# A change to a kernel

A Trainium2 kernel in raw Bass. Each change is traced through the code before it is run; then its result is given, and at the end why.

## The inputs

From the reference program:

~~~python
kernel_name = 'mk_macaron_d1_jaxref_r4_9d5a06'
~~~

The reference program's inputs, by name, type and shape:

~~~text
L0_attn_x: float32 [4, 1024, 256]
L0_attn_lnq_s: float32 [256]
L0_attn_lnq_b: float32 [256]
L0_attn_Wq: float32 [256, 1024]
L0_attn_bq: float32 [1024]
L0_attn_lnk_s: float32 [256]
L0_attn_lnk_b: float32 [256]
L0_attn_Wk: float32 [256, 1024]
L0_attn_bk: float32 [1024]
L0_attn_lnv_s: float32 [256]
L0_attn_lnv_b: float32 [256]
L0_attn_Wv: float32 [256, 1024]
L0_attn_bv: float32 [1024]
L0_attn_Wo: float32 [1024, 256]
L0_attn_bo: float32 [256]
L0_attn_lnm_s: float32 [256]
L0_attn_lnm_b: float32 [256]
L0_attn_W1: float32 [256, 512]
L0_attn_b1: float32 [512]
L0_attn_W2: float32 [512, 256]
L0_attn_b2: float32 [256]
L0_ffn_gate_W: float32 [256, 8]
L0_ffn_W1: float32 [8, 256, 128]
L0_ffn_b1: float32 [8, 128]
L0_ffn_W2: float32 [8, 128, 256]
L0_ffn_b2: float32 [8, 256]
L0_ffn_Ws1: float32 [256, 128]
L0_ffn_bs1: float32 [128]
L0_ffn_Ws2: float32 [128, 256]
L0_ffn_bs2: float32 [256]
L0_ffn_route_scale: float32 []
~~~

## The kernel

This version passes the check below. Parts that the changes do not touch are left out, as marked.

~~~python
from contextlib import ExitStack
import numpy as np
import concourse.bass as bass
from concourse import mybir
F32 = mybir.dt.float32
F32R = mybir.dt.float32r
U32 = mybir.dt.uint32
ALU = mybir.AluOpType
ACT = mybir.ActivationFunctionType
AX = mybir.AxisListType
P = 128
B, S, D = 4, 1024, 256
TOK = B * S
H, HD = 16, 64
AHD = H * HD
E, HID = 8, 128
NE = E + 1
MH = 2 * D
DC = D // P
BT = 512
NT = BT // P
NB = TOK // BT
# ... lines 23 to 42 left out
class Rooms:
    def __init__(self):
        self.small = Room(0, 3)
        self.loads = Room(3, 22)
        self.xin = Room(25, 8)
        self.second = Room(33, 24)
        self.first = Room(57, 48)
        self.wide = Room(105, 64)
        self.rows = Room(169, 16)
        self.tail = Room(185, 20)
        self.kept = Room(205, 2)
# ... lines 54 to 56 left out
        self.kept = {}
# ... lines 58 to 62 left out
    def sb(self, name, shape, dt=F32, room=None):
        if room is not None:
            return self.nc.alloc_sbuf_tensor_at(f"{self.tag}_{name}", shape, dt, offset=room.take(shape))
        return self.ctx.enter_context(self.nc.sbuf_tensor(f"{self.tag}_{name}", shape, dt))
    def ps(self, name, shape, bank=None):
# ... lines 68 to 74 left out
        return self.ctx.enter_context(self.nc.semaphore(f"{self.tag}_{name}"))
# ... lines 76 to 81 stand in the diff
        WHOLE.append(Whole(nc))
    whole = WHOLE[-1]
    kept = whole.kept
    rooms = Rooms()
    m = Bank(nc, whole.ctx, tag)
    if tail:
        ident = m.sb("ident", [P, P], room=rooms.kept)
        b2s = m.sb("b2s", [P, D], F32R, room=rooms.kept)
        mhalf = m.sb("mhalf", [P, NT], room=rooms.kept)
        b1 = m.sb("b1", [P, NE], room=rooms.small)
# ... lines 92 to 99 left out
        kept.update(ident=ident, b2s=b2s, mhalf=mhalf, b1=b1, gwp=gwp, rsc=rsc, iota=iota, ebase=ebase, bias=bias,
                    w1=w1_kept, w2=w2_kept, sel=sel_kept, small=rooms.small.at, last=rooms.kept.at)
        sel_in = m.sb("sel_in", [P, E * P], room=rooms.loads)
        w1_in = m.sb("w1_in", [P, DC * NE * HID], room=rooms.loads)
        w2_in = m.sb("w2_in", [P, NE * D], room=rooms.loads)
        xin = m.sb("xin", [P, 2, NT, D], room=rooms.xin)
        w2p = m.sb("w2p", [P, 2, NE * D], F32R, room=rooms.second)
        gated = m.sb("gated", [P, 3, BT], room=rooms.second)
        w1p = m.sb("w1p", [P, 2, DC * NE * HID], F32R, room=rooms.first)
        xT = m.sb("xT", [P, 2, DC, 2, BT], F32R, room=rooms.first)
        sel = m.sb("sel", [P, E * P], F32R, room=rooms.first)
        xn = m.sb("xn", [P, NT, D], room=rooms.first)
        gpad = m.sb("gpad", [P, NT, P], room=rooms.first)
        gst = m.sb("gst", [P, 2, BT], F32R, room=rooms.first)
# ... lines 114 to 120 stand in the diff
        zT = m.sb("zT", [P, DC, 2, BT], F32R, room=rooms.tail)
        qkv_s = m.sb("qkv_s", [P, DC, 2, AHD], F32R, room=rooms.wide)
# ... lines 123 to 130 left out
        HID_BANK, GBC_BANK, ACC_BANK, AUX_BANK = 0, 2, 4, 6
    else:
        rooms.small.at = kept["small"]
        rooms.tail.skip(4)
        rooms.first.skip(16)
        ident, b2s, mhalf, b1, gwp = (kept[x] for x in ("ident", "b2s", "mhalf", "b1", "gwp"))
        rsc, iota, ebase = (kept[x] for x in ("rsc", "iota", "ebase"))
        w1p = m.sb("w1p", [P, 2, DC * NE * HID], F32R, room=rooms.loads)
# ... lines 139 to 144 stand in the diff
        xT = m.sb("xT", [P, 2, DC, 2, BT], F32R, room=rooms.rows)
        xn = m.sb("xn", [P, NT, D], room=rooms.second)
        gst = m.sb("gst", [P, 2, BT], F32R, room=rooms.second)
        hp = m.sb("hp", [P, 3, 2, BT], F32R, room=rooms.first)
# ... lines 149 to 154 stand in the diff
    gl = m.sb("gl", [P, NT, E], room=rooms.small)
# ... lines 156 to 162 left out
    ga = m.sb("ga", [P, NT, E], room=rooms.small)
    gb_ = m.sb("gb_", [P, NT, E], room=rooms.small)
    ghi = m.sb("ghi", [P, NT, E], F32R, room=rooms.small)
    hid = m.ps("hid", [P, 2, BT], HID_BANK)
    gbc = m.ps("gbc", [P, 2, BT], GBC_BANK)
# ... lines 168 to 176 stand in the diff
    s = {n: m.sem(n) for n in names.split()}
# ... lines 178 to 180 left out
    def shared(e):
        return e == 0
    def weights_of(e):
        return (e - 1) % NE
# ... lines 185 to 197 stand in the diff
    def on_sync(sp):
        def first_loads():
            sp.dma_start(xin[:, 0], rows_of(src, 0)).then_inc(s["x_in"], 16)
            for to, from_ in ((ident, w["ident"]), (gw_in, w["gw"]), (iota, w["iota"]),
                              (rsc, w["rscale"].partition_broadcast(P))):
# ... lines 203 to 209 stand in the diff
            sp.dma_start(w2_in[:], w["w2"]).then_inc(s["w2_in"], 16)
            sp.dma_start(ln[:], w["ln_qkv"]).then_inc(s["qkv_in"], 16)
            sp.dma_start(c_in[:], w["c_qkv"]).then_inc(s["qkv_in"], 16)
# ... lines 213 to 225 stand in the diff
            sp.dma_start(w1p[:].bitcast(F32), kept["w1"]).then_inc(s["w1_back"], 16)
            sp.dma_start(sel[:].bitcast(F32), kept["sel"]).then_inc(s["w1_back"], 16)
        def second_back():
            sp.dma_start(w2p[:].bitcast(F32), kept["w2"]).then_inc(s["w2_back"], 16)
            sp.wait_ge(s["xn"], 1)
# ... lines 231 to 238 stand in the diff
            sp.wait_ge(s["zT_lo"], (i + 2) * DC)
# ... lines 240 to 242 left out
        def store_rows(i, to):
            sp.wait_ge(s["res"], i * 2 + 2)
            sp.dma_start(to, res[:]).then_inc(s["res_out"], 16)
# ... lines 246 to 252 stand in the diff
                again = rows_of(src, fixed(i))
            if has(i, -1):
                to = rows_of(dst, fixed(i - 1))
                if tail:
                    z_to = rows_of(tail["z"], fixed(i - 1))
            if tail and has(i, -2):
                store_zT(i - 2, zT_rows(fixed(i - 2)))
            if has(i, -1):
                sp.wait_ge(s["res"], i * 2)
            if has(i):
                sp.dma_start(xres[:], again).then_inc(s["xres"], 16)
            if has(i, -1):
                store_rows(i - 1, to)
            if has(i, 2):
                sp.wait_ge(s["xn"], i + 2)
# ... lines 268 to 273 stand in the diff
        if tail:
# ... lines 275 to 296 left out
        return dict(store_zT_ahead=lambda: store_zT(NB - 2, zT_rows(NB - 2)),
                    store_rows=lambda: store_rows(NB - 1, rows_of(dst, NB - 1)),
                    store_z=lambda: store_z(NB - 1, rows_of(tail["z"], NB - 1)),
                    store_zT=lambda: store_zT(NB - 1, zT_rows(NB - 1)))
    def on_scalar(act):
# ... lines 302 to 312 left out
        def qkv_hi(k, c):
# ... lines 314 to 320 left out
            act.activation(qkv_s[:, c, 0], qkv_in[:, k, c], ACT.Identity, scale=ln[:, k, c, 0:1])\
                .then_inc(s["qkv_hi"], 1)
# ... lines 323 to 332 stand in the diff
                act.wait_ge(s["zT_out"], i * 16 + 16)
            act.activation(zT[:, c, 0], ps, ACT.Identity).then_inc(s["zT_hi"], 1)
        def hi(i, e, first):
# ... lines 336 to 344 left out
        def body(i, par, first, last):
            for e in range(NE):
                act.wait_ge(s["hid"], i * NE + e + 1)
                if e >= 3 or not first:
                    act.wait_ge(s["h_lo"], i * NE + e - 2)
                act.activation(act_out[:, e % 3], hid[:, (par + e) % 2], ACT.Gelu,
                               bias=b1[:, weights_of(e):weights_of(e) + 1]).then_inc(s["gelu"], 1)
                if e > 0:
# ... lines 353 to 360 stand in the diff
                    zn_norm(i - 1)
                if e == 8 and tail and not first:
                    for c in range(DC):
                        zt_hi(i - 1, c, aux[:, c])
                if tail and (first or last):
                    for k, c in QKV_AT.get((first, e), ()):
                        qkv_hi(k, c)
                if tail and last and e in SUMS_AT:
                    bias_product(SUMS_AT[e])
        if tail:
# ... lines 371 to 373 left out
            act.wait_ge(s["gate_in"], 64)
# ... lines 375 to 387 stand in the diff
        else:
            whole.mlp["scalar"](act, dict(xt_hi=lambda: xt_hi(0, 0)))
            act.preload_act_table(ACT.Gelu)
        over_blocks(act, body)
        hi(NB - 1, E, False)
        return dict(z_norm=lambda: z_norm(NB - 1), zn_norm=lambda: zn_norm(NB - 1),
# ... lines 394 to 400 stand in the diff
            pool.memset(gpad[:], 0.0).then_inc(s["padded"], 1)
            pool.wait_ge(s["padded"], 1)
            pool.memset(gpad[:, :, 2 * E:LOW + E + 1:LOW - E], 1.0).then_inc(s["padded"], 1)
            pool.wait_ge(s["padded"], 2)
        def rstds(stats, ready, rstd, veps, powed, n, minus_mean=None):
# ... lines 406 to 412 left out
        def x_rstd(i):
            rstds(mv, s["stats"], rs, s["veps"], s["rstd"], i + 1)
        def z_rstds(i, which):
            n = i * 2 + which + 1
            rstds(zmv, s["z_stats"], zrs, s["z_veps"], s["z_rs"], n, zshift)
            pool.wait_ge(s["z_rs"], n)
            pool.tensor_tensor(zshift[:], zshift[:], zrs[:], ALU.mult).then_inc(s["z_rstd"], 1)
        def expneg(i):
            pool.wait_ge(s["neg"], i + 1)
# ... lines 422 to 439 stand in the diff
        return dict(z_rstds=lambda which: z_rstds(NB - 1, which))
    def on_vector(dve):
        def norm_stats(x, t6, out, bn, stats, nbn):
# ... lines 443 to 447 left out
            for t in range(NT):
# ... lines 449 to 455 stand in the diff
            if not first:
                dve.wait_ge(s["xT_ps"], i * DC)
            for t in range(NT):
# ... lines 459 to 471 stand in the diff
            dve.scalar_tensor_tensor(out=nl[:], in0=ps[:, :, 0], scalar=-1.0, in1=gl[:],
                                     op0=ALU.mult, op1=ALU.add).then_inc(s["neg"], 1)
# ... lines 474 to 494 left out
        def gates(i):
            link = linker(i * GC + 6)
            dve.tensor_tensor(ws[:], top[:, :, 0], top[:, :, 1], ALU.add)
            link(dve.tensor_copy(idf[:], idx[:]))
            link(dve.reciprocal(ws[:], ws[:]))
            for k in range(TOP):
                o = dve.tensor_tensor(wt[:, :, k], top[:, :, k], ws[:], ALU.mult)
            link(o)
            places = iota[:].unsqueeze(1).broadcast_to([P, NT, E])
            dve.tensor_tensor(ga[:], places, idf[:, :, 0:1].broadcast_to([P, NT, E]), ALU.is_equal)
            link(dve.tensor_tensor(gb_[:], places, idf[:, :, 1:2].broadcast_to([P, NT, E]), ALU.is_equal))
            dve.tensor_tensor(ga[:], ga[:], wt[:, :, 0:1].broadcast_to([P, NT, E]), ALU.mult)
            link(dve.tensor_tensor(gb_[:], gb_[:], wt[:, :, 1:2].broadcast_to([P, NT, E]), ALU.mult))
            link(dve.tensor_tensor(ga[:], ga[:], gb_[:], ALU.add))
            dve.tensor_copy(ghi[:], ga[:]).then_inc(s["gate"], 1)
            dve.wait_ge(s["gate"], (i + 1) * GC)
# ... lines 511 to 525 stand in the diff
            dve.tensor_tensor(hp[:, e % 3, 1], from_[:, e % 3], hp[:, e % 3, 0].bitcast(F32),
                              ALU.subtract).then_inc(s["h_lo"], 1)
# ... lines 528 to 546 left out
        def bias_sum(k):
            dve.wait_ge(s["scaled"], k + 1)
# ... lines 549 to 557 stand in the diff
        def qkv_bias(ps, n, which):
# ... lines 559 to 567 left out
        dve.sem_inc(s["res_out"], 16)
        if tail:
            dve.sem_inc(s["zT_lo"], DC)
            x_stats(0, 0)
            x_norm(0, 0, True)
# ... lines 573 to 587 stand in the diff
            def gates_ahead():
                dve.wait_ge(s["padded"], 2)
                choices(0)
                gates(0)
            whole.mlp["vector"](dve, dict(x_stats=lambda: x_stats(0, 0), x_norm=lambda: x_norm(0, 0, True),
                                          xt_lo=lambda: xt_lo(0, 0), neg_logits=lambda: neg_logits(0), gates=gates_ahead))
# ... lines 594 to 632 stand in the diff
                if tail and first and e == 2:
# ... lines 634 to 644 left out
        return dict(z_stats=lambda: z_stats(NB - 1), zz_stats=lambda: zz_stats(NB - 1),
# ... lines 646 to 673 stand in the diff
            if e >= 2 or not first:
                pe.wait_ge(s["gelu"], i * NE + e - 1)
            n = 0
            x = weights_of(e)
            for c in range(DC):
                for a, b in PARTS:
                    o = pe.matmul(hid[:, (par + e) % 2], w1p[:, a, (c * NE + x) * HID:(c * NE + x + 1) * HID],
                                  xT[:, par, c, b], start=(n == 0), stop=(n == 5))
# ... lines 682 to 714 stand in the diff
                for a, b in PARTS:
                    o = pe.matmul(acc[:, t], hp[:, e % 3, a, t * P:(t + 1) * P],
# ... lines 717 to 743 left out
        def body(i, par, first, last):
            for e in range(NE):
# ... lines 746 to 753 left out
                gate(i, e, par, first)
                if e >= 2:
# ... lines 756 to 773 stand in the diff
            keep_warm(20)
            transposes(0, xn, s["xn"], s["xT_ps"])
            keep_warm(22)
# ... lines 777 to 783 stand in the diff
        over_blocks(pe, body)
# ... lines 785 to 792 left out
        return dict(zT_up=zT_up, bias=later_bias)
# ... lines 794 to 814 left out
def attention_phase(nc, turns, tag, w, zT, w_split, bias, att):
    PAIRS = AHD // P
# ... lines 817 to 824 left out
    kept = whole.kept
    f = whole.ffn_sems
    m = Bank(nc, whole.ctx, tag)
    rooms = Rooms()
    rooms.kept.at = kept["last"]
    ident, bsb = kept["ident"], kept["bias"]
# ... lines 831 to 836 left out
    staged = m.sb("staged", [P, 2, BT], room=rooms.xin)
# ... lines 838 to 843 left out
    half = m.sb("half", [P, 2, BT], room=rooms.tail)
    ao = m.sb("ao", [P, 2, 2, BT], room=rooms.tail)
    pj = m.ps("pj", [P, BT], 0)
    ov = m.ps("ov", [P, BT], 1)
    tr = m.ps("tr", [P, 2, BT], 2)
    sc = m.ps("sc", [P, 2, S], 4)
# ... lines 850 to 856 stand in the diff
          STEPS + 9: ("Q", 1), STEPS + 11: ("V", 1), STEPS + 13: ("V", 2), STEPS + 15: ("V", 3)}
# ... lines 858 to 860 left out
    PER = sum(x is not None for x in PLAN)
    AHEAD = len(FIRST) + sum(x is not None for x in PLAN_FIRST) - PER
# ... lines 863 to 868 left out
        ahead = len(FIRST) if isinstance(it, int) and it == 0 else it * PER + AHEAD
# ... lines 870 to 908 left out
    def on_sync(sp, ahead):
        rest = whole.ffn["sync"](sp)
        def fixed(x):
            return x if isinstance(x, int) else sp.snap(x)
# ... lines 913 to 939 left out
        def store(it, slot, pairs):
            b, hp = pair_of(it, slot)
# ... lines 942 to 949 stand in the diff
# ... lines 950 to 1037 left out
        for n, (kind, part) in enumerate(FIRST):
# ... lines 1039 to 1109 left out
            pool.tensor_scalar(hi[0], x0, 1.0, 1.0, ALU.mult, ALU.mult).then_inc(s["head0_hi"], 1)
            pool.tensor_scalar(hi[1], x1, 1.0, 1.0, ALU.mult, ALU.mult).then_inc(s["head1_hi"], 1)
# ... lines 1112 to 1115 left out
            pool.tensor_tensor(lo[1], x1, hi[1].bitcast(F32), ALU.subtract).then_inc(s["split"], 1)
            pool.wait_ge(s["split"], n + 1)
        for n, (kind, part) in enumerate(FIRST):
# ... lines 1119 to 1121 left out
                pool.sem_inc(s["split"], 4)
# ... lines 1123 to 1128 left out
                pool.tensor_scalar(hi[0], x0, 1.0, 1.0, ALU.mult, ALU.mult).then_inc(s["head0_hi"], 1)
# ... lines 1130 to 1143 left out
        def body(it, first, last):
            for k in steps(last):
                if (k > 0 and not last) or (k == 0 and not first):
                    normalise(it * ITER + k - 1, (k - 1) % ITER)
                v = finished_at(k, first)
                if v and v[2] % 4 == 3:
                    pool.wait_ge(s["ov_read"], it * BLOCKS + v[2] + 1)
                    pool.wait_ge(s["half"], it * BLOCKS + v[2] + 1)
                    pool.tensor_tensor(ao[:, v[0]], ao[:, v[0]], half[:], ALU.add).then_inc(s["att"], 1)
                if k > 0 or not first:
                    lows(it, k - 1) if k > 0 else lows(it - 1, ITER - 1)
                if not last and piece_at(it, k):
                    kind, part, n, slot = piece_at(it, k)
                    if kind == "V":
                        values_hi(part, n, slot, alike(it, k, "V"))
                    else:
                        pool.wait_ge(s["normed"], it * ITER + k)
                        heads_hi(kind, part, n, slot, (k // STEPS + 1) % 2, alike(it, k, kind))
                if first and k in (1, 3):
                    rest["z_rstds"](k // 3)
                if ends(it) and k >= STEPS:
                    ahead["weights"](k - STEPS)
        over_iterations(pool, body)
    def on_vector(dve, ahead):
        rest = whole.ffn["vector"](dve)
        for n, (kind, part) in enumerate(FIRST):
            if kind != "V":
# ... lines 1171 to 1178 stand in the diff
                v = finished_at(k, first)
# ... lines 1180 to 1250 left out
        for n, (kind, part) in enumerate(FIRST):
# ... lines 1252 to 1333 left out
    whole.att = dict(sync=on_sync, scalar=on_scalar, gpsimd=on_gpsimd, vector=on_vector, tensor=on_tensor)
    whole.att_sems = s
def mlp_phase(nc, turns, tag, w, att, z, x1, x2):
    PAIRS = AHD // P
    HP = PAIRS // 2
    HC = MH // P
    PARTS = ((0, 0), (0, 1), (1, 0))
    whole = WHOLE[-1]
    kept = whole.kept
    f, a = whole.ffn_sems, whole.att_sems
    m = Bank(nc, whole.ctx, tag)
    rooms = Rooms()
    rooms.kept.at = kept["last"]
    ident, mhalf = kept["ident"], kept["mhalf"]
    ln = m.sb("ln", [P, DC, 2], room=rooms.kept)
    b1_in = m.sb("b1_in", [P, HC], room=rooms.kept)
    b1 = m.sb("b1", [P, HC], room=rooms.kept)
    st6 = m.sb("st6", [P, NT, 6], room=rooms.kept)
    mv = m.sb("mv", [P, NT, 2], room=rooms.kept)
    rs = m.sb("rs", [P, NT], room=rooms.kept)
    shift = m.sb("shift", [P, NT], room=rooms.kept)
    wo_in = m.sb("wo_in", [P, PAIRS, D], room=rooms.loads)
    w1_in = m.sb("w1_in", [P, DC, MH], room=rooms.loads)
    w2_in = m.sb("w2_in", [P, HC, D], room=rooms.loads)
# ... lines 1358 to 1361 left out
    xin = m.sb("xin", [P, 2, NT, D], room=rooms.first)
# ... lines 1363 to 1369 left out
    act_out = m.sb("act_out", [P, HC, BT], room=rooms.wide)
# ... lines 1371 to 1375 left out
    hn = m.sb("hn", [P, NT, D], room=rooms.second)
    w2 = m.sb("w2", [P, 2, HC, D], F32R, room=rooms.second)
    res = m.sb("res", [P, NT, D], room=rooms.tail)
    rooms.tail.skip(8)
    zin = m.sb("zin", [P, 2, NT, D], room=rooms.tail)
    hT_ps = m.ps("hT_ps", [P, DC, BT], 0)
    hid = m.ps("hid", [P, 2, BT], 2)
# ... lines 1383 to 1390 stand in the diff
        with eng.Fori(0, (NB - 4) // 2) as it:
# ... lines 1392 to 1395 left out
    def has(i, ahead=0):
        return not isinstance(i, int) or 0 <= i + ahead < NB
    def on_sync(sp, ahead):
        def fixed(i):
            return i if isinstance(i, int) else sp.snap(i)
        def rows_of(ap, i):
            return ap.rearrange("(n t p) d -> n p t d", t=NT, p=P)[bass.ds(i, 1)].rearrange("n p t d -> p (n t) d")
# ... lines 1403 to 1429 left out
        for half in range(2):
# ... lines 1431 to 1486 left out
        for half in range(2):
            att_hi(1, 1, half)
        def body(i, par):
            if has(i, -1):
                gelu(i - 1, 0)
                for hc in range(1, HC):
                    gelu(i - 1, hc)
                    hid_hi(i - 1, hc - 1)
                hid_hi(i - 1, HC - 1)
            if has(i):
                act.wait_ge(s["rstd"], i + 1)
                if has(i, -1):
                    act.wait_ge(s["hT_ps"], i * DC)
                for t in range(NT):
                    o = act.activation(hn[:, t], h[:, t], ACT.Identity, bias=shift[:, t:t + 1], scale=rs[:, t:t + 1])
                o.then_inc(s["hn"], 1)
            if has(i, 2):
                att_hi(i + 2, par, 0)
            if isinstance(i, int) and i == NB - 1:
                ahead["xt_hi"]()
            if has(i):
                hT_hi(i)
            if has(i, 2):
                att_hi(i + 2, par, 1)
        over_steps(act, body)
    def on_gpsimd(pool, ahead):
# ... lines 1513 to 1522 left out
        def weights(n):
# ... lines 1524 to 1529 left out
                pool.tensor_scalar(wo[:, 0, g], wo_in[:, g], 1.0, 1.0, ALU.mult, ALU.mult).then_inc(s["w_hi"], 1)
# ... lines 1531 to 1538 left out
                pool.tensor_scalar(w2[:, 0], w2_in[:], 1.0, 1.0, ALU.mult, ALU.mult).then_inc(s["w_hi"], 1)
            if n == 6:
                pool.wait_ge(s["w_hi"], 3)
                pool.tensor_tensor(w2[:, 1], w2_in[:], w2[:, 0].bitcast(F32), ALU.subtract).then_inc(s["w_ready"], 1)
            if n == 8:
# ... lines 1544 to 1555 stand in the diff
        whole.att["gpsimd"](pool, dict(weights=weights))
        def body(i, par):
            if isinstance(i, int) and i == NB - 3:
                ahead["pad"]()
            if has(i):
                x_bias(i, par)
                if has(i, -1):
                    pool.wait_ge(s["hn"], i)
                pool.wait_ge(s["stats"], i + 1)
# ... lines 1565 to 1573 stand in the diff
            if has(i, 1):
                z_bias(i + 1, 1 - par)
            if isinstance(i, int) and i == NB - 2:
                ahead["x_rstd"]()
            if isinstance(i, int) and i == NB - 1:
                ahead["expneg"]()
        over_steps(pool, body)
    def on_vector(dve, ahead):
# ... lines 1582 to 1586 left out
        def hid_lo(i, hc):
            dve.wait_ge(s["hid_hi"], i * HC + hc + 1)
            dve.tensor_tensor(hid_s[:, hc, 1], act_out[:, hc], hid_s[:, hc, 0].bitcast(F32),
# ... lines 1590 to 1596 stand in the diff
            att_lo(1, 1, half)
# ... lines 1598 to 1637 left out
                dve.tensor_tensor(res[:], acc[:], xin[:, 1 - par], ALU.add).then_inc(s["res"], 1)
# ... lines 1639 to 1708 left out
    whole.mlp = dict(sync=on_sync, scalar=on_scalar, gpsimd=on_gpsimd, vector=on_vector, tensor=on_tensor, res=s["res"])
# ... lines 1710 to 1721 left out
        return nc.dram_tensor(name, shape, dt, kind="Internal").ap()
# ... lines 1723 to 1734 left out
    sel = _np.zeros((P, E, P), _np.float32)
    for e in range(E):
        sel[e, e] = sel[E + e, e] = 1.0
    give("sel", sel.reshape(P, E * P))
    rows = _np.zeros((P, 2), _np.float32)
# ... lines 1740 to 1756 left out
    att = scratch("att", (AHD // P, P, TOK))
# ... lines 1758 to 1765 left out
~~~

## The check

Each version is built for the chip and then run in the instruction-level simulator with its race detector on. The run must end, and the outputs must be finite and agree with the reference within bounds. A version can fail by a data race, a semaphore race, a deadlock, NaN or inf, wrong values, a read of memory that it has not written, or a refusal by the build. The simulator fills memory that was never written with NaN and refuses most reads of bytes that still belong to an earlier tile. The race detector takes semaphore waits and drains, with what follows from them, as order. Queue order serves between TensorE's matmuls and transposes, except in the row-tile case below; on another engine it does not order a compute instruction's write after an earlier compute instruction's read, whatever the distance. It also counts as data races, when nothing orders them, two engines on one PSUM bank and 32-partition quadrant, reads included; two matmuls from different row tiles of one tiling mode into one bank and quadrant; and two Pool instructions in which different Q7 cores both read or both write the same 16 partitions, the cores being counted from each operand's start partition. A wait on an engine's compute instruction covers its earlier compute instructions. Most reads of SBUF or PSUM bytes last written under another tensor's name are refused, padding included.

## Change 1, to the kernel above

~~~diff
--- before.py
+++ after.py
@@ -76,6 +76,7 @@
 def ffn_phase(nc, turns, tag, src, dst, w, tail):
     PAIRS = AHD // P
     LOW = 32
+    EXACT = 64
     AT_ONCE = 1
     QS = float(D) ** -0.5
     if tail:
@@ -114,7 +115,9 @@
         hp = m.sb("hp", [P, 3, 2, BT], F32R, room=rooms.wide)
         act_out = m.sb("act_out", [P, 3, BT], room=rooms.wide)
         b2_in = m.sb("b2_in", [P, D], room=rooms.wide)
-        xres = m.sb("xres", [P, NT, D], room=rooms.rows)
+        xres = m.sb("xres", [P, NT, D], room=rooms.wide)
+        gB = m.sb("gB", [P, E, BT], room=rooms.rows)
+        gf = m.sb("gf", [P, BT], room=Rooms().loads)
         res = m.sb("res", [P, NT, D], room=rooms.tail)
         zz = m.sb("zz", [P, NT, D], room=rooms.tail)
         zn = m.sb("zn", [P, NT, D], room=rooms.tail)
@@ -139,6 +142,8 @@
         w2p = m.sb("w2p", [P, 2, NE * D], F32R, room=rooms.wide)
         xres = m.sb("xres", [P, NT, D], room=rooms.wide)
         res = m.sb("res", [P, NT, D], room=rooms.wide)
+        gB = m.sb("gB", [P, E, BT], room=rooms.wide)
+        gf = m.sb("gf", [P, BT], room=rooms.wide)
         sel = m.sb("sel", [P, E * P], F32R, room=rooms.tail)
         gpad = m.sb("gpad", [P, NT, P], room=rooms.tail)
         xin = m.sb("xin", [P, 2, NT, D], room=rooms.xin)
@@ -149,6 +154,7 @@
         act_out = m.sb("act_out", [P, 3, BT], room=rooms.first)
         gated = m.sb("gated", [P, 3, BT], room=rooms.first)
         HID_BANK, GBC_BANK, ACC_BANK, AUX_BANK = 2, 0, 6, 4
+    gate_rows = nc.dram_tensor(f"{tag}_gate_rows", (E, BT), F32, kind="Internal").ap()
     st6 = m.sb("st6", [P, NT, 6], room=rooms.small)
     mv = m.sb("mv", [P, NT, 2], room=rooms.small)
     rs = m.sb("rs", [P, NT], room=rooms.small)
@@ -168,9 +174,10 @@
     acc = m.ps("acc", [P, NT, D], ACC_BANK)
     aux = m.ps("aux", [P, 2, BT], AUX_BANK)
     names = ("veps x_in xres bn stats rstd xn xT_ps xT_hi xT_lo logits neg expneg "
-             "gate gpad gT_ps gst hid gelu gbc gated h_hi h_lo out res res_out padded")
+             "gate gpad gT_ps gst hid gelu gbc gated h_hi h_lo out res res_out padded "
+             "gf gates_out gates_in0 gates_in1")
     if tail:
-        names += " gate_in w1_in w2_in zeroed gw_hi w1_hi w2_hi sel gw_lo w1_lo w2_lo b2_hi b2_stack kept"
+        names += " gate_in w1_in w2_in gw_hi w_hi rounded gw_lo w_lo b2_stack kept"
         names += " z_veps z_bn z_stats z_rs z_rstd z zn zT_ps zT_hi zT_lo zT_out z_out qkv_in v_in sel_in scaled summed qs qkv_hi qkv_lo qkv_out bias_ps bias"
     else:
         names += " w1_back w2_back"
@@ -185,13 +192,22 @@
     QKV_AT = {(True, 3): ((0, 0),), (True, 5): ((0, 1),), (True, 8): ((1, 0), (1, 1)),
               (False, 0): ((2, 0),), (False, 1): ((2, 1),)}
     SUMS_AT = {4: 0, 6: 1, 7: 2}
-    def later(first):
-        return 2 if tail and first else 0
+    STEADY = dict(up_x=0, logits=1, neg=2, choices=4, gates=5, up_gates=6, gf=7, stack=7)
+    FIRST = dict(norm=2, up_x=3, logits=4, neg=5, choices=7, gates=7, up_gates=8, gf=8, stack=8) if tail else \
+        dict(stats=0, norm=1, up_x=2, logits=3, neg=4, choices=6, gates=7, up_gates=8, gf=8, stack=8)
+    def now(what, e, first):
+        return (FIRST if first else STEADY).get(what) == e
+    def has(i, ahead=0):
+        return not isinstance(i, int) or 0 <= i + ahead < NB
+    def up_bank(first):
+        return aux if first else gbc
     def over_blocks(eng, body):
         body(0, 0, True, False)
-        with eng.Fori(0, (NB - 2) // 2) as it:
+        with eng.Fori(0, (NB - 4) // 2) as it:
             body(it * 2 + 1, 1, False, False)
             body(it * 2 + 2, 0, False, False)
+        body(NB - 3, 1, False, False)
+        body(NB - 2, 0, False, False)
         body(NB - 1, 1, False, True)
     def rows_of(ap, i):
         return ap.rearrange("(n t p) d -> n p t d", t=NT, p=P)[bass.ds(i, 1)].rearrange("n p t d -> p (n t) d")
@@ -203,7 +219,8 @@
                 sp.dma_start(to[:], from_).then_inc(s["gate_in"], 16)
             for to, from_ in ((b1[:], w["b1"]), (w1_in[:], w["w1"])):
                 sp.dma_start(to, from_).then_inc(s["w1_in"], 16)
-            sp.wait_ge(s["zeroed"], 1)
+            sp.dma_start(xin[:, 1], rows_of(src, 1)).then_inc(s["sel_in"], 16)
+            sp.wait_ge(s["padded"], 1)
             for at, to in ((0, E), (E, 2 * E + 1), (LOW, LOW + NE)):
                 sp.dma_start(b2_in[at:to], w["b2"][0:to - at]).then_inc(s["sel_in"], 16)
             sp.dma_start(sel_in[:], w["sel"]).then_inc(s["sel_in"], 16)
@@ -213,13 +230,11 @@
             for k in range(2):
                 sp.dma_start(qkv_in[:, k], w["w_qkv"][k]).then_inc(s["qkv_in"], 16)
             sp.dma_start(qkv_in[:, 2], w["w_qkv"][2]).then_inc(s["v_in"], 16)
-            sp.wait_ge(s["xn"], 1)
-            sp.dma_start(xin[:, 1], rows_of(src, 1)).then_inc(s["x_in"], 16)
         def keep_weights():
-            sp.wait_ge(s["w1_lo"], 1)
+            sp.wait_ge(s["w_lo"], 1)
             sp.dma_start(kept["w1"], w1p[:].bitcast(F32)).then_inc(s["kept"], 16)
             sp.dma_start(kept["sel"], sel[:].bitcast(F32)).then_inc(s["kept"], 16)
-            sp.wait_ge(s["w2_lo"], 2)
+            sp.wait_ge(s["w_lo"], 3)
             sp.dma_start(kept["w2"], w2p[:].bitcast(F32)).then_inc(s["kept"], 16)
         def weights_back():
             sp.wait_ge(whole.ffn_sems["kept"], 48)
@@ -231,8 +246,6 @@
             sp.dma_start(xin[:, 1], rows_of(src, 1)).then_inc(s["x_in"], 16)
         def rows_ahead():
             sp.dma_start(xin[:, 0], rows_of(src, 0)).then_inc(s["x_in"], 16)
-        def has(i, ahead=0):
-            return not isinstance(i, int) or 0 <= i + ahead < NB
         def fixed(i):
             return i if isinstance(i, int) else sp.snap(i)
         def store_zT(i, to):
@@ -246,7 +259,21 @@
         def store_z(i, to):
             sp.wait_ge(s["z"], i + 1)
             sp.dma_start(to, zz[:]).then_inc(s["z_out"], 16)
+        def gates_across(i, counts):
+            copied, out, used = counts
+            half = E // 2
+            sp.wait_ge(s["gf"], copied)
+            sp.dma_start(gate_rows, gf[EXACT:EXACT + E]).then_inc(s["gates_out"], 16)
+            sp.wait_ge(s["gates_out"], out)
+            for h in range(2):
+                if h == 1:
+                    sp.wait_ge(s["gated"], used)
+                sp.dma_start(gB[:, h * half:(h + 1) * half].rearrange("p e t -> p (e t)"),
+                             gate_rows[h * half:(h + 1) * half].rearrange("e t -> (e t)").unsqueeze(0).partition_broadcast(P))\
+                    .then_inc(s["gates_in%d" % h], 16)
         def body(i, par):
+            if has(i, 1):
+                counts = [fixed(n) for n in (i + 1, i * 16 + 16, i * E + E)]
             if has(i, 2):
                 ahead = rows_of(src, fixed(i + 2))
             if has(i):
@@ -268,6 +295,8 @@
                 sp.dma_start(xin[:, par], ahead).then_inc(s["x_in"], 16)
             if tail and has(i, -1):
                 store_z(i - 1, z_to)
+            if has(i, 1):
+                gates_across(i, counts)
         def store_qkv(k):
             sp.wait_ge(s["qkv_lo"], (k + 1) * DC)
             sp.dma_start(tail["w_split"][k], qkv_s[:].bitcast(F32)).then_inc(s["qkv_out"], 16)
@@ -323,10 +352,15 @@
         def bias_product(k):
             act.wait_ge(s["qkv_lo"], (k + 1) * DC)
             act.activation(qkv_in[:, k, 1], qkv_in[:, k, 1], ACT.Identity, scale=ln[:, k, 1, 1:2]).then_inc(s["scaled"], 1)
-        def xt_hi(i, par):
+        def xt_hi(i, par, ps=aux):
             for c in range(DC):
                 act.wait_ge(s["xT_ps"], i * DC + c + 1)
-                act.activation(xT[:, par, c, 0], aux[:, c], ACT.Identity).then_inc(s["xT_hi"], 1)
+                act.activation(xT[:, par, c, 0], ps[:, c], ACT.Identity).then_inc(s["xT_hi"], 1)
+        def gate_copy(i, first):
+            act.wait_ge(s["gT_ps"], i + 1)
+            if not first:
+                act.wait_ge(s["gates_out"], (i - 1) * 16)
+            act.activation(gf[EXACT:EXACT + E], up_bank(first)[EXACT:EXACT + E, 0], ACT.Identity).then_inc(s["gf"], 1)
         def zt_hi(i, c, ps):
             act.wait_ge(s["zT_ps"], i * DC + c + 1)
             if c == 0:
@@ -353,8 +387,10 @@
                     hi(i, e - 1, first)
                 elif not first:
                     hi(i - 1, E, False)
-                if e == 2 + later(first) and not last:
-                    xt_hi(i + 1, 1 - par)
+                if now("up_x", e, first) and not last:
+                    xt_hi(i + 1, 1 - par, up_bank(first))
+                if now("gf", e, first) and not last:
+                    gate_copy(i + 1, first)
                 if e == 4 and tail and not first:
                     z_norm(i - 1)
                 if e == 7 and tail and not first:
@@ -375,13 +411,13 @@
             act.activation(gwp[:, :, 0, :], gw_in[:].rearrange("p (c e) -> p c e", c=DC), ACT.Identity)\
                 .then_inc(s["gw_hi"], 1)
             act.wait_ge(s["w1_in"], 32)
-            act.activation(w1p[:, 0], w1_in[:], ACT.Identity).then_inc(s["w1_hi"], 1)
+            act.activation(w1p[:, 0], w1_in[:], ACT.Identity).then_inc(s["w_hi"], 1)
             xt_hi(0, 0)
-            act.wait_ge(s["sel_in"], 64)
-            act.activation(b2s[:], b2_in[:], ACT.Identity).then_inc(s["b2_hi"], 1)
-            act.activation(sel[:], sel_in[:], ACT.Identity).then_inc(s["sel"], 1)
+            act.wait_ge(s["sel_in"], 80)
+            act.activation(b2s[:], b2_in[:], ACT.Identity).then_inc(s["rounded"], 1)
+            act.activation(sel[:], sel_in[:], ACT.Identity).then_inc(s["rounded"], 1)
             act.wait_ge(s["w2_in"], 16)
-            act.activation(w2p[:, 0], w2_in[:], ACT.Identity).then_inc(s["w2_hi"], 1)
+            act.activation(w2p[:, 0], w2_in[:], ACT.Identity).then_inc(s["w_hi"], 1)
             act.wait_ge(s["neg"], 1)
             act.activation(nl[:], nl[:], ACT.Exp).then_inc(s["expneg"], 1)
             act.preload_act_table(ACT.Gelu)
@@ -394,7 +430,7 @@
                     zt_hi=lambda c, ps: zt_hi(NB - 1, c, ps))
     def on_gpsimd(pool):
         def first_fills():
-            pool.memset(b2_in[:], 0.0).then_inc(s["zeroed"], 1)
+            pool.memset(b2_in[:], 0.0)
             pool.memset(mhalf[:], -0.5)
             pool.memset(ebase[:], E_NUM)
         def pad():
@@ -422,18 +458,20 @@
             pool.tensor_tensor(nl[:].rearrange("p t e -> p (t e)"), ebase[:],
                                nl[:].rearrange("p t e -> p (t e)"), ALU.pow).then_inc(s["expneg"], 1)
         def body(i, par, first, last):
-            if not last:
-                x_rstd(i + 1)
-            if tail and not first:
-                z_rstds(i - 1, 0)
+            if first and not tail:
+                x_rstd(1)
             if not last:
                 expneg(i + 1)
             if tail and not first:
+                z_rstds(i - 1, 0)
                 z_rstds(i - 1, 1)
+            if has(i, 2):
+                x_rstd(i + 2)
         if tail:
             first_fills()
             pad()
             x_rstd(0)
+            x_rstd(1)
         else:
             whole.mlp["gpsimd"](pool, dict(pad=pad, x_rstd=lambda: x_rstd(0), expneg=lambda: expneg(0)))
         over_blocks(pool, body)
@@ -449,7 +487,10 @@
                 o = dve.bn_aggr(out[:, t], t6[:, t])
             o.then_inc(stats, 1)
         def x_stats(i, par):
-            dve.wait_ge(s["x_in"], i * 16 + 16)
+            if tail and isinstance(i, int) and i == 1:
+                dve.wait_ge(s["sel_in"], 80)
+            else:
+                dve.wait_ge(s["x_in"], (i - 1) * 16 + 16 if tail and not (isinstance(i, int) and i == 0) else i * 16 + 16)
             norm_stats(xin[:, par], st6, mv, s["bn"], s["stats"], i + 1)
         def x_norm(i, par, first):
             dve.wait_ge(s["rstd"], i + 1)
@@ -459,13 +500,13 @@
                 o = dve.tensor_scalar(xn[:, t], xin[:, par, t], mv[:, t, 0:1], rs[:, t:t + 1],
                                       ALU.subtract, ALU.mult)
             o.then_inc(s["xn"], 1)
-        def xt_lo(i, par):
+        def xt_lo(i, par, ps=aux):
             for c in range(DC):
                 dve.wait_ge(s["xT_hi"], i * DC + c + 1)
-                dve.tensor_tensor(xT[:, par, c, 1], aux[:, c], xT[:, par, c, 0].bitcast(F32),
+                dve.tensor_tensor(xT[:, par, c, 1], ps[:, c], xT[:, par, c, 0].bitcast(F32),
                                   ALU.subtract).then_inc(s["xT_lo"], 1)
-        def neg_logits(i):
-            ps = aux[:, 0, 0:NT * 2 * E].rearrange("p (t k e) -> p t k e", t=NT, k=2)
+        def neg_logits(i, bank=aux):
+            ps = bank[:, 0, 0:NT * 2 * E].rearrange("p (t k e) -> p t k e", t=NT, k=2)
             dve.wait_ge(s["logits"], i + 1)
             dve.tensor_scalar(gl[:], ps[:, :, 1], -1.0, None, ALU.mult).then_inc(s["gate"], 1)
             dve.wait_ge(s["gate"], i * GC + 1)
@@ -511,15 +552,23 @@
             g = ghi[:].bitcast(F32)
             dve.tensor_copy(gpad[:, :, 0:E], g)
             dve.tensor_copy(gpad[:, :, LOW:LOW + E], g)
+            dve.tensor_copy(gpad[:, :, EXACT:EXACT + E], ga[:])
             dve.tensor_tensor(gpad[:, :, E:2 * E], ga[:], g, ALU.subtract).then_inc(s["gpad"], 1)
-        def gate_stack(i, par):
-            dve.wait_ge(s["gT_ps"], i + 1)
-            dve.tensor_copy(gst[:, par], aux[:, 0]).then_inc(s["gst"], 1)
-        def gating(i, e):
+        def gate_stack(i, par, bank):
+            if isinstance(i, int) and i == 0:
+                dve.wait_ge(s["gT_ps"], 1)
+            else:
+                dve.wait_ge(s["gf"], i)
+            dve.tensor_copy(gst[:, par], bank[:, 0]).then_inc(s["gst"], 1)
+        def gating(i, e, first):
             dve.wait_ge(s["gelu"], i * NE + e + 1)
-            dve.wait_ge(s["gbc"], i * E + e)
-            dve.tensor_tensor(gated[:, e % 3], gbc[:, (e - 1) % 2], act_out[:, e % 3],
-                              ALU.mult).then_inc(s["gated"], 1)
+            if first:
+                dve.wait_ge(s["gbc"], e)
+                gate = gbc[:, (e - 1) % 2]
+            else:
+                dve.wait_ge(s["gates_in%d" % ((e - 1) // (E // 2))], i * 16)
+                gate = gB[:, e - 1]
+            dve.tensor_tensor(gated[:, e % 3], gate, act_out[:, e % 3], ALU.mult).then_inc(s["gated"], 1)
         def lo(i, e):
             dve.wait_ge(s["h_hi"], i * NE + e + 1)
             from_ = act_out if shared(e) else gated
@@ -549,9 +598,9 @@
             dve.scalar_tensor_tensor(out=qkv_in[:, k, 0], in0=qkv_in[:, k, 0], scalar=ln[:, k, 0, 1:2], in1=qkv_in[:, k, 1],
                                      op0=ALU.mult, op1=ALU.add).then_inc(s["summed"], 1)
         def w2_low(which):
-            dve.wait_ge(s["w2_hi"], 1)
+            dve.wait_ge(s["w_hi"], 2)
             dve.tensor_tensor(w2p[:, 1, which], w2_in[:, which], w2p[:, 0, which].bitcast(F32), ALU.subtract)\
-                .then_inc(s["w2_lo"], 1)
+                .then_inc(s["w_lo"], 1)
         def zt_lo(i, c, ps):
             dve.wait_ge(s["zT_hi"], i * DC + c + 1)
             dve.tensor_tensor(zT[:, c, 1], ps, zT[:, c, 0].bitcast(F32), ALU.subtract).then_inc(s["zT_lo"], 1)
@@ -573,15 +622,16 @@
             dve.wait_ge(s["gw_hi"], 1)
             dve.tensor_tensor(gwp[:, :, 1, :], gw_in[:].rearrange("p (c e) -> p c e", c=DC),
                               gwp[:, :, 0, :].bitcast(F32), ALU.subtract).then_inc(s["gw_lo"], 1)
+            x_stats(1, 1)
             xt_lo(0, 0)
-            dve.wait_ge(s["w1_hi"], 1)
-            dve.tensor_tensor(w1p[:, 1], w1_in[:], w1p[:, 0].bitcast(F32), ALU.subtract).then_inc(s["w1_lo"], 1)
+            dve.wait_ge(s["w_hi"], 1)
+            dve.tensor_tensor(w1p[:, 1], w1_in[:], w1p[:, 0].bitcast(F32), ALU.subtract).then_inc(s["w_lo"], 1)
             neg_logits(0)
             dve.wait_ge(s["padded"], 2)
             choices(0)
             gates(0)
             lo(0, 0)
-            dve.wait_ge(s["b2_hi"], 1)
+            dve.wait_ge(s["rounded"], 1)
             low = slice(LOW, 2 * LOW)
             dve.tensor_tensor(b2s[low], b2_in[low], b2s[low].bitcast(F32), ALU.subtract).then_inc(s["b2_stack"], 1)
         else:
@@ -594,39 +644,46 @@
         def body(i, par, first, last):
             for e in range(NE):
                 if not shared(e):
-                    gating(i, e)
+                    gating(i, e, first)
                 if e == 1 and not first:
                     result(i - 1)
                 if e > 0 and not (tail and first and e == 1):
                     lo(i, e - 1)
                 elif e == 0 and not first:
                     lo(i - 1, NE - 1)
-                if e == 0:
-                    gate_stack(i, par)
+                if e == 0 and first:
+                    gate_stack(0, 0, aux)
                 if tail and first and e == 0:
                     qkv_bias(gbc[:, 1], 1, FIRST_BIAS)
                     w2_low(slice((NE - 1) * D, NE * D))
                 if tail and first and e == 1:
                     w2_low(slice(0, (NE - 1) * D))
                 if not last:
-                    if e == 0 + later(first):
+                    if now("stats", e, first):
                         x_stats(i + 1, 1 - par)
-                    if e == 1 + later(first):
+                    if now("norm", e, first):
                         x_norm(i + 1, 1 - par, False)
-                    if e == 2 + later(first):
-                        xt_lo(i + 1, 1 - par)
-                    if e == 4 + later(first):
-                        neg_logits(i + 1)
+                    if now("up_x", e, first):
+                        xt_lo(i + 1, 1 - par, up_bank(first))
+                    if now("neg", e, first):
+                        neg_logits(i + 1, up_bank(first))
                 if tail and not first:
                     if e == 3:
                         z_stats(i - 1)
                     if e == 5:
                         zz_stats(i - 1)
                 if not last:
-                    if e == 7 + later(first) // 2:
+                    if now("choices", e, first):
                         choices(i + 1)
+                    if now("gates", e, first):
+                        gates(i + 1)
+                    if now("stack", e, first):
+                        gate_stack(i + 1, 1 - par, up_bank(first))
+                if has(i, 2):
+                    if e == 7:
+                        x_stats(i + 2, par)
                     if e == 8:
-                        gates(i + 1)
+                        x_norm(i + 2, par, False)
                 if tail and not first and e == 8:
                     for c in range(DC):
                         zt_lo(i - 1, c, aux[:, c])
@@ -646,28 +703,28 @@
                     bias=lambda ps: qkv_bias(ps, 2, LATER_BIAS),
                     zt_lo=lambda c, ps: zt_lo(NB - 1, c, ps))
     def on_tensor(pe):
-        def transposes(i, from_, ready, done):
+        def transposes(i, from_, ready, done, ps=aux):
             pe.wait_ge(ready, i + 1)
             for c in range(DC):
                 for t in range(NT):
-                    o = pe.transpose(aux[:, c, t * P:(t + 1) * P], from_[:, t, c * P:(c + 1) * P], ident[:])
+                    o = pe.transpose(ps[:, c, t * P:(t + 1) * P], from_[:, t, c * P:(c + 1) * P], ident[:])
                 o.then_inc(done, 1)
-        def logits(i, par):
+        def logits(i, par, bank=aux):
             pe.wait_ge(s["xT_lo"], i * DC + DC)
             for t in range(NT):
                 for c in range(DC):
                     for k in range(2):
                         n = 2 * E if k == 0 else E
-                        o = pe.matmul(aux[:, 0, t * 2 * E:t * 2 * E + n],
+                        o = pe.matmul(bank[:, 0, t * 2 * E:t * 2 * E + n],
                                       xT[:, par, c, k, t * P:(t + 1) * P],
                                       gwp[:, c].rearrange("p k e -> p (k e)")[:, 0:n],
                                       start=(t == 0 and c == 0 and k == 0), stop=(c == DC - 1 and k == 1),
                                       skip_group_check=True)
             o.then_inc(s["logits"], 1)
-        def gates_up(i):
+        def gates_up(i, bank=aux):
             pe.wait_ge(s["gpad"], i + 1)
             for t in range(NT):
-                o = pe.transpose(aux[:, 0, t * P:(t + 1) * P], gpad[:, t], ident[:])
+                o = pe.transpose(bank[:, 0, t * P:(t + 1) * P], gpad[:, t], ident[:])
             o.then_inc(s["gT_ps"], 1)
         PARTS = ((0, 0), (0, 1), (1, 0))
         def first_layer(i, e, par, first):
@@ -682,33 +739,34 @@
                     n += 1
             o.then_inc(s["hid"], 1)
         def gate(i, e, par, first):
-            if shared(e):
+            if shared(e) or not first:
                 return
             if e == 1:
                 pe.wait_ge(s["gst"], i + 1)
-                if tail and first:
-                    pe.wait_ge(s["sel"], 1)
+                if tail:
+                    pe.wait_ge(s["rounded"], 2)
             if tail and first and e == 2:
                 pe.wait_ge(s["bias"], 2)
-            if e >= 3 or not first:
-                pe.wait_ge(s["gated"], i * E + e - 2)
+            if e >= 3:
+                pe.wait_ge(s["gated"], e - 2)
             pe.matmul(gbc[:, (e - 1) % 2], sel[:, (e - 1) * P:e * P], gst[:, par],
                       start=True, stop=True).then_inc(s["gbc"], 1)
         def second_layer(i, e, par, first):
             if e == 0:
                 if first and tail:
-                    pe.wait_ge(s["w2_lo"], 1)
+                    pe.wait_ge(s["w_lo"], 2)
                     pe.wait_ge(s["b2_stack"], 1)
                 elif first:
                     pe.wait_ge(s["w2_back"], 16)
                     pe.wait_ge(whole.mlp["res"], NB)
+                pe.wait_ge(s["gst"], i + 1)
                 for t in range(NT):
                     if not first and t % 2 == 0:
                         pe.wait_ge(s["res"], i * 2 - 1 + t // 2)
                     pe.matmul(acc[:, t], gst[:, par, t * P:(t + 1) * P], b2s[:],
                               start=(t % 2 == 0), stop=False, skip_group_check=True)
             if first and tail and e == 1:
-                pe.wait_ge(s["w2_lo"], 2)
+                pe.wait_ge(s["w_lo"], 3)
             pe.wait_ge(s["h_lo"], i * NE + e + 1)
             x = weights_of(e)
             for t in range(NT):
@@ -756,18 +814,19 @@
                     second_layer(i, e - 2, par, first)
                 elif not first:
                     second_layer(i - 1, E - 1 + e, 1 - par, False)
-                if e == 0 and not first:
-                    if tail:
-                        pe.wait_ge(s["zT_lo"], (i - 1) * DC + 1)
-                    gates_up(i)
                 if not last:
-                    if e == 2 + later(first):
-                        transposes(i + 1, xn, s["xn"], s["xT_ps"])
-                    if e == 3 + later(first):
-                        logits(i + 1, 1 - par)
+                    if now("up_x", e, first):
+                        if not first:
+                            pe.wait_ge(s["gated"], i * E)
+                            pe.wait_ge(s["gst"], i + 1)
+                            pe.wait_ge(s["gf"], i)
+                        transposes(i + 1, xn, s["xn"], s["xT_ps"], up_bank(first))
+                    if now("logits", e, first):
+                        logits(i + 1, 1 - par, up_bank(first))
+                    if now("up_gates", e, first):
+                        gates_up(i + 1, up_bank(first))
                 if e == 8 and tail and not first:
-                    if not last:
-                        pe.wait_ge(s["neg"], i + 2)
+                    pe.wait_ge(s["zT_lo"], i * DC)
                     transposes(i - 1, zn, s["zn"], s["zT_ps"])
         if tail:
             pe.wait_ge(s["gate_in"], 64)
@@ -777,7 +836,7 @@
             pe.wait_ge(s["gw_lo"], 1)
             logits(0, 0)
             keep_warm(6)
-            pe.wait_ge(s["w1_lo"], 1)
+            pe.wait_ge(s["w_lo"], 1)
         else:
             whole.mlp["tensor"](pe, dict(transposes=lambda: transposes(0, xn, s["xn"], s["xT_ps"]), logits=lambda: logits(0, 0)))
             pe.wait_ge(s["w1_back"], 32)
@@ -850,7 +909,7 @@
     kept.update(last=rooms.kept.at, pj=pj)
     s = {n: m.sem(n) for n in (
         "z_in wqk_in wv_in v_in k_dup sc masked negmax exp rden normed tr tr_hi tr_lo "
-        "pj staged head0_hi head1_hi head0_lo v_hi first_split split pv half ov_read att att_out").split()}
+        "pj staged head0_hi head1_hi v_hi first_split split pv half ov_read att att_out").split()}
     FIRST = [("K", 0), ("K", 1), ("Q", 0), ("Q", 1), ("V", 0)]
     AT = {1: ("K", 0), 3: ("K", 1), 5: ("Q", 0), 9: ("Q", 1),
           STEPS + 1: ("K", 0), STEPS + 3: ("K", 1), STEPS + 5: ("Q", 0), STEPS + 7: ("V", 0),
@@ -942,8 +1001,7 @@
             to = att[bass.ds(fixed(hp), 1), :, bass.ds(fixed(b * S), S)].rearrange("g p t -> p (g t)")
             sp.wait_ge(s["att"], pairs)
             sp.dma_start(to, ao[:, slot].rearrange("p h t -> p (h t)")).then_inc(s["att_out"], 16)
-        sp.wait_ge(f["w1_lo"], 1)
-        sp.wait_ge(f["w2_lo"], 2)
+        sp.wait_ge(f["w_lo"], 3)
         sp.wait_ge(f["qkv_out"], 16 * 3)
         sp.wait_ge(f["kept"], 16 * 3)
         load_wqk(0, 0)
@@ -1171,8 +1229,8 @@
                 xs, hi, lo = parts_of(kind, part, n % 2, 0)
                 for x in range(2):
                     dve.wait_ge(s["head%d_hi" % x], n + 1)
-                    dve.tensor_tensor(lo[x], xs[x], hi[x].bitcast(F32), ALU.subtract)\
-                        .then_inc(s["first_split" if x else "head0_lo"], 1)
+                    o = dve.tensor_tensor(lo[x], xs[x], hi[x].bitcast(F32), ALU.subtract)
+                o.then_inc(s["first_split"], 1)
         def body(it, first, last):
             for k in steps(last):
                 u = it * ITER + k
@@ -1383,8 +1441,8 @@
     proj = m.ps("proj", [P, NT, D], 4)
     acc = m.ps("acc", [P, NT, D], 6)
     s = {n: m.sem(n) for n in (
-        "w_in w1_scaled w_hi w_ready b1_ps b1 att_in0 att_in1 att_hi att_lo z_in x_in zb x_b proj h bn stats "
-        "veps powed rstd hn hT_ps hT_hi hT_lo hid gelu hid_hi hid_lo acc x_h res res_out").split()}
+        "w_in w_hi w_ready b1_ps att_in0 att_in1 att_hi att_lo z_in x_in zb x_b proj h bn stats "
+        "veps rstd hn hT_ps hT_hi hT_lo hid gelu hid_hi hid_lo acc x_h res res_out").split()}
     NW = 7
     def over_steps(eng, body):
         body(0, 0)
@@ -1544,12 +1602,12 @@
                 pool.wait_ge(s["b1_ps"], 1)
                 for c in range(DC):
                     o = pool.tensor_scalar(w1_in[:, c], w1_in[:, c], ln[:, c, 0:1], 1.0, ALU.mult, ALU.mult)
-                o.then_inc(s["w1_scaled"], 1)
+                o.then_inc(s["w_hi"], 1)
             if n == 9:
-                pool.wait_ge(s["w1_scaled"], 1)
+                pool.wait_ge(s["w_hi"], 4)
                 pool.tensor_scalar(w1[:, 0], w1_in[:], 1.0, 1.0, ALU.mult, ALU.mult).then_inc(s["w_hi"], 1)
             if n == 10:
-                pool.wait_ge(s["w_hi"], 4)
+                pool.wait_ge(s["w_hi"], 5)
                 pool.tensor_tensor(w1[:, 1], w1_in[:], w1[:, 0].bitcast(F32), ALU.subtract).then_inc(s["w_ready"], 1)
             if n == 12:
                 z_bias(0, 0)
@@ -1565,9 +1623,9 @@
                 stand_alone(pool, turns)
                 pool.tensor_scalar(shift[:], mv[:, :, 0], -1.0, 0.0, ALU.mult, ALU.add)
                 pool.tensor_scalar(rs[:], mv[:, :, 1], EPS, None, ALU.add).then_inc(s["veps"], 1)
-                pool.wait_ge(s["veps"], i + 1)
-                pool.tensor_tensor(rs[:], rs[:], mhalf[:], ALU.pow).then_inc(s["powed"], 1)
-                pool.wait_ge(s["powed"], i + 1)
+                pool.wait_ge(s["veps"], i * 2 + 1)
+                pool.tensor_tensor(rs[:], rs[:], mhalf[:], ALU.pow).then_inc(s["veps"], 1)
+                pool.wait_ge(s["veps"], i * 2 + 2)
                 pool.tensor_tensor(shift[:], shift[:], rs[:], ALU.mult).then_inc(s["rstd"], 1)
                 pool.wait_ge(s["x_b"], i + 1)
                 pool.tensor_tensor(xin[:, par], xin[:, par], h[:], ALU.add).then_inc(s["x_h"], 1)
@@ -1590,7 +1648,7 @@
                               ALU.subtract).then_inc(s["hid_lo"], 1)
         def first_bias():
             dve.wait_ge(s["b1_ps"], 1)
-            dve.tensor_tensor(b1[:], kept["pj"][:, 0:HC], b1_in[:], ALU.add).then_inc(s["b1"], 1)
+            dve.tensor_tensor(b1[:], kept["pj"][:, 0:HC], b1_in[:], ALU.add)
         whole.att["vector"](dve, dict(b1=first_bias, att_lo=lambda half: att_lo(0, 0, half)))
         dve.sem_inc(s["res_out"], 16)
         for half in range(2):
~~~

### Trace

1. The hunks in order.
- Constants: `EXACT = 64`.
- Tail tensors: `xres` moves from `rows` to `wide`; `gB` (16 KiB) goes into `rows`, and `gf` (2 KiB) at the start of `loads`. In the other phase both go into `wide`.
- `gate_rows` is one DRAM buffer.
- Semaphores: `gf gates_out gates_in0 gates_in1` are new. `w_hi w_lo rounded` merge older ones, and `zeroed` becomes `padded`.
- Schedule: the STEADY/FIRST tables; `over_blocks` peels two more blocks.
- Sync: block 1's rows load early on `sel_in`; `gates_across` is new.
- Scalar: `gate_copy`; `xt_hi` takes a bank. Pool: reordered, `x_rstd` one block further ahead.
- Vector: stats and norm run two blocks ahead, an EXACT copy goes into `gpad`, `gate_stack` and `gating` are rewritten.
- Tensor: steady-state transposes, logits and gates go to `gbc`; selector matmuls run only in block 0.
- Attention: `head0_lo` goes. MLP: `w1_scaled`, `b1` and `powed` go.

2. Space. `gB` is 8*512*4 = 16384 bytes, exactly the `rows` room. In tail `wide`, hp 12 + act_out 6 + b2_in 1 + xres 4 + qkv_s 16 = 39 KiB of 64; a 24 KiB `qkv_in` there would make 63. The lines placing it are left out, so the total cannot be formed. The other phase has 18+4+4+16+2 = 44 KiB of 64 in the printed `wide` lines. Semaphores: +8 for two phases, -7+3 in tail, -3 in MLP, -1 in attention: net 0.

3. Does `gf` collide with `sel_in` (loads, 3 to 7 KiB)? ACT reads `sel_in` and later writes `gf` itself; queue order does not cover that. `gate_copy(1)` waits `gT_ps` >= 2. PE issues that transpose at e=8 of block 0, after `pe.wait_ge(s["rounded"], 2)` at e=1, which is the increment of the `sel_in` read. Closed. Only partitions 64..71 of `gf` are written and only those are read.

4. Trips: NB = 8. `body(0)`, Fori of 2 trips gives 1..4, then 5 (par 1), 6 (par 0), 7. `has(i,2)` is true at 5 and false at 6; symbolic i reaches at most 4. Right.

5. Block 1's rows. `sel_in` totals 1+3+1 DMAs = 80, and both waiters ask 80. `x_in` is then 16 for block 0 and 32 for block 2; the formula gives (2-1)*16+16 = 32. In steady state, the load of i+2 waits `xn` >= i+2, and x_norm(i+1) ran in body i-1 at e=8. Only one such load is in flight.
`b2_in` is zeroed without an increment, but `padded` 1 is on a later Pool instruction, which covers it.

6. `mv`, `rs` and `st6` are single. `x_stats(1,1)` follows x_norm(0) on DVE. The body of `norm_stats` is partly left out; its `bn` argument indicates a wait between bn_stats and bn_aggr, which would cover x_norm's read of `mv`. Pool overwrites `rs` only after `stats` 2, an increment later than x_norm(0) on DVE.
Pool order in a steady body is expneg, z 0, z 1, x_rstd(i+2); DVE produces neg at e=2, z_stats at 3, zz_stats at 5, x_stats at 7. The orders agree. First body: neg at 5 (tail) or 4, x_stats(2) at 7, also in order.

7. Gate values. `gpad` columns 64..71 hold exact `ga`; after the transpose they are rows 64..71. They also enter `gst`. Do they disturb the bias product? `b2_in` is zero above row 40, and `b2s` copies it and alters only rows 32..63, so rows 64..71 contribute zero. `sel` has ones only in rows e and E+e. The `ga` copy stands after the wait `(i + 1) * GC`. Closed.

8. Counts. `gf` for block n is n, `gates_out` 16n, each `gates_in` 16n. Body 0: sync waits gf 1, out 16, gated 8. Body 1: gating(1,1) waits gates_in0 16; gate_copy(2) waits gates_out 16; sync waits gf 2, out 32, gated 16. Body 6: gf 7, gated 56; body 7 has no transfer. Consistent.

9. Is half 0 of `gB` overwritten while read? That DMA has no `gated` wait; it stands behind gf >= i+1. ACT's copy is at e=7, after its wait h_lo >= 9i+5, which is lo(i,4) and stands after gating(i,5) on DVE. Thus gatings 1..4 are done. Half 1 waits gated >= 8i+8. Closed.
`gate_rows` is rewritten while earlier broadcasts read it? The same chain has DVE past gating(i,1) and gating(i,5), which between them wait both gates_in semaphores at 16i. Closed. The first write-to-read goes through the `gates_out` wait, the completion order the Trainium skill (DMA: Bandwidth & Descriptors) asks for.

10. PSUM `gbc` in steady state. `transposes(i+1)` waits gated >= 8i (block 0 readings over), gst >= i+1 and gf >= i (previous gate readings over). Logits wait for xT_lo; gates_up waits gpad, behind neg_logits. Are ACT and DVE on one bank together? The PSUM page of the Trainium skill makes even two reads a collision. `gate_stack` waits gf, so DVE reads after ACT; xt_lo waits xT_hi per c, and the next c is another bank. In block 0 `aux` is used likewise, and PE passes gst 1 at e=1 before transposes(1) at e=3.
z transposes use `aux` at e=8 with zT_lo >= i*DC: block i-2 ends at (i-2+2)*DC, since DC is added at the start. For i=1, the `aux` gate readings are covered by the e=0 waits gst 2 and gf 1.

11. Overwrites. `gst[1-par]` is written after gf i+1, behind PE's second_layer(i-1,0) through gT_ps. `gpad` is rewritten after gate_stack of the previous block, which waited gT_ps or gf. `xn` waits xT_ps of the preceding transposes. `xT[1-par]` follows PE transposes issued after block i-1's first layers.

12. Deadlock, body i. PE e=0 needs xn i+2, gst i+1, gated 8i, all from body i-1. DVE e=0 needs xT_hi, which ACT gives at e=0 from that PE step. DVE e=5 gives gpad, PE e=6 transposes, ACT e=7 copies, DVE e=7 stacks, then x_stats(i+2), whose load sync issues before `store_z` and `gates_across`. Block 0: neg 5, gates 7, up_gates 8, gf 8, stack 8, each behind its source. ACT's gate_copy stands before qkv_hi(1, ...) at e=8, so a later store_qkv(0) cannot block it. The order of sync stores in lines 275 to 296 is left out.

13. Merged semaphores. `w_lo`: w1 1, then w2 slices 2 and 3, all DVE; PE waits 1, 2, 3. `w_hi` in tail: ACT 1, 2. MLP `w_hi`: 3 after w2, scaling 4, w1 5; the waits are 4 and 5. `veps`: 2i+1, 2i+2. `first_split` sits on the second head's lo, covering the first. `b1`: DVE writes it before its later increments, and ACT's gelu waits `hid`, fed by PE after DVE's hT_lo.

14. `xres` in tail `wide` is last read by result(NB-1). Attention tensors over those bytes, and their first writers, are left out. `gB` in the other phase is first written after gf 1, behind PE, ACT and DVE of the MLP. The broadcast source `unsqueeze(0).partition_broadcast(P)` against a [P, 2048] destination depends on builder shape handling not printed.

15. Weighing: no printed line yields a fault. The riskiest new access is the unguarded DMA into half 0 of `gB`, closed by `act.wait_ge(s["h_lo"], i * NE + e - 2)` ahead of `gate_copy`. What remains is placement in left-out lines. The forecast is a pass.

Verdict before the run: it passes the check (chance of passing: 77 in 100).

### Result

The version passed the check. It also gave the right result on a Trainium2 chip.

## Why change 1 passed

A near version failed with a data race:

~~~text
PsumBankConflict: PSUM bank conflict (core 0): DVE READ(f_aux) and the earlier Activation READ(f_aux) both use PSUM bank 6, partitions 64-95, and nothing orders them: the earlier instruction is Activation instruction #30 and engine DVE is only synchronized with Activation instructions through #29.
Prior Instruction I-904 : ACT Activation wait:S[f_gT_ps]>=2 out=[dt.float32@f_gf_75_set+32768:[[512, 8], [1, 512]]] in=[dt.float32@f_aux_set+65536:[[1024, 8], [1, 512]], 0, 1, 0] func=ActivationFunctionType.Identity  update:S[f_gf]++1
[cut]
~~~

From that version to this one:

~~~diff
--- before.py
+++ after.py
@@ -556,5 +556,8 @@
             dve.tensor_tensor(gpad[:, :, E:2 * E], ga[:], g, ALU.subtract).then_inc(s["gpad"], 1)
         def gate_stack(i, par, bank):
-            dve.wait_ge(s["gT_ps"], i + 1)
+            if isinstance(i, int) and i == 0:
+                dve.wait_ge(s["gT_ps"], 1)
+            else:
+                dve.wait_ge(s["gf"], i)
             dve.tensor_copy(gst[:, par], bank[:, 0]).then_inc(s["gst"], 1)
         def gating(i, e, first):
~~~

The easiest place to break was the pair of readers of one PSUM bank. For each later block, `gate_copy` on ACT reads rows 64 to 71 of `up_bank(first)[EXACT:EXACT + E, 0]`, and `gate_stack` on DVE reads all of `bank[:, 0]`. Both need the same `gT_ps` count. Two engines reading one bank and quadrant already collide, by the PSUM page of the Trainium skill and by the stated rule of the race detector.

In the near version `gate_stack` waited only on `gT_ps`, and neither reader waited for the other. Its message names that pair in `f_aux`, bank 6, partitions 64-95: the ACT instruction waits `S[f_gT_ps]>=2` and updates `S[f_gf]++1`, and DVE was synchronized only through #29, one short of #30.

This version makes DVE wait for that update: `dve.wait_ge(s["gf"], i)`. Block n's copy is the n-th `gf` increment, so the count fits. Block 0 has no `gate_copy`, hence its separate wait `gT_ps` 1. The next PE use of the bank in the steady state waits `gated`, `gst` and `gf`.

The other new risk, refilling `gB`, is held by the `gated` wait for half 1 and by the `h_lo` wait ahead of `gate_copy` for half 0.

The trace in hindsight. The forecast was right. Step 10 decided it: it saw that DVE and ACT would share a bank and closed it with the `gf` wait, the very line the near version lacked. Step 9 closes the `gB` refill soundly: at e=7 the wait is 9i+5, which `lo(i, 4)` gives after `gating(i, 5)`.

Steps 2, 6, 12 and 14 rested partly on left-out lines: the full `wide` sum, the waits inside `norm_stats`, the later sync stores, and the attention tensors over `xres`. Step 14 also left the broadcast shape to the builder. The result settles that the build accepts it and that the simulator finds no race or deadlock there; the chip run gave the right result.

To carry over. When a change adds a second engine's read of the same PSUM bank and quadrant, and both engines await one producer semaphore, check that one reader waits for the other's completion, since two reads in one bank and quadrant collide when nothing orders them.
